# Layer 1 input side: the strong experts' folded input bias moved from PE bias matmuls to per-partition DVE adds on the hidden sums

A Trainium2 kernel in raw Bass, reviewed for correctness before it was run.

## The reference

~~~python
import numpy as np
import jax
import jax.numpy as jnp
def _softmax(x, axis=-1):
    return jax.nn.softmax(x, axis=axis)
def _gelu(x):
    return jax.nn.gelu(x, approximate=True)
def _silu(x):
    return jax.nn.silu(x)
def _sigmoid(x):
    return jax.nn.sigmoid(x)
def _layernorm(x, axis=-1, eps=1e-05):
    m = jnp.mean(x, axis=axis, keepdims=True)
    v = jnp.var(x, axis=axis, keepdims=True)
    return (x - m) / jnp.sqrt(v + eps)
def _scatter_add(tgt, idx, src, axis=0):
    return tgt.at[idx].add(src)
def _segment_sum(src, seg, n):
    return jax.ops.segment_sum(src, seg, n)
kernel_name = 'mk_gnn_preln_d4_gnn_r16_dd09b7'
def setup_inputs(seed: int=0):
    np.random.seed(seed)
    _w = jnp.asarray
    def _rec_inputs():
        import jax
        import jax.numpy as jnp
        _gk = jax.random.key(seed)
        x = -0.000202 + 1 * jax.random.normal(jax.random.fold_in(_gk, 1), (6250, 128), jnp.float32)
        _s = jax.random.randint(jax.random.fold_in(_gk, 2), (50000,), 0, 6250, jnp.int32)
        _d = jax.random.randint(jax.random.fold_in(_gk, 3), (50000,), 0, 6250, jnp.int32)
        _loop = jnp.arange(6250, dtype=jnp.int32)
        src = jnp.concatenate([_s, _d, _loop])
        dst = jnp.concatenate([_d, _s, _loop])
        _o = jnp.argsort(dst, stable=True)
        src = src[_o]
        dst = dst[_o]
        edge_type_500 = jax.random.randint(jax.random.fold_in(_gk, 14), (106250,), 0, 500, jnp.int32)
        return (x, src, dst, edge_type_500)
    x, src, dst, edge_type_500 = _rec_inputs()
    def _L0_gnn_setup():
        import jax, jax.numpy as jnp
        import numpy as np
        N_NODES = 3125
        N_EDGES = 37500
        N_RELS = 500
        D = 128
        key = jax.random.key(seed)
        ks = jax.random.split(key, 8)
        h = jax.random.normal(ks[0], (N_NODES, D), dtype=jnp.float32)
        norm = jax.random.uniform(ks[1], (N_NODES, 1), dtype=jnp.float32)
        rel_emb = jax.random.normal(ks[2], (N_RELS, D), dtype=jnp.float32)
        lim = np.sqrt(6.0 / (D + D)) * np.sqrt(2.0)
        W_neighbor = jax.random.uniform(ks[3], (D, D), dtype=jnp.float32, minval=-lim, maxval=lim)
        loop_weight = jax.random.uniform(ks[4], (D, D), dtype=jnp.float32, minval=-lim, maxval=lim)
        edge_src = jax.random.randint(ks[5], (N_EDGES,), 0, N_NODES, dtype=jnp.int64 if jax.config.jax_enable_x64 else jnp.int32)
        edge_dst = jax.random.randint(ks[6], (N_EDGES,), 0, N_NODES, dtype=edge_src.dtype)
        edge_type = jax.random.randint(ks[7], (N_EDGES,), 0, N_RELS, dtype=edge_src.dtype)
        return {'h': h, 'norm': norm, 'rel_emb': rel_emb, 'W_neighbor': W_neighbor, 'loop_weight': loop_weight, 'edge_src': edge_src, 'edge_dst': edge_dst, 'edge_type': edge_type}
    _L0_gnn_all = _L0_gnn_setup()
    _L0_gnn_in = {k: v for k, v in _L0_gnn_all.items() if k in ('rel_emb', 'W_neighbor', 'loop_weight')}
    del _L0_gnn_all
    def _L1_gnn_setup():
        import jax, jax.numpy as jnp
        import numpy as np
        TOPK = 2
        key = jax.random.key(seed)
        ks = jax.random.split(key, 18)
        N, E = (1250, 20000)
        IN, H, OUT, L = (128, 256, 128, 3)
        NW, NS = (4, 4)
        NE = NW + NS
        def w(k, shape, fan):
            return jax.random.normal(k, shape, dtype=jnp.float32) / np.float32(np.sqrt(fan))
        inp = {'x': jax.random.normal(ks[0], (N, IN), dtype=jnp.float32), 'edge_index': jax.random.randint(ks[1], (2, E), 0, N, dtype=jnp.int64), 'W_in': w(ks[2], (IN, H), IN), 'b_in': jnp.zeros((H,), jnp.float32), 'router_W': w(ks[3], (L, 2 * H, NE), 2 * H), 'router_b': jnp.zeros((L, NE), jnp.float32), 'weak_W': w(ks[4], (L, NW, H, H), H), 'weak_b': jnp.zeros((L, NW, H), jnp.float32), 'strong_W1': w(ks[5], (L, NS, H, 2 * H), H), 'strong_b1': jnp.zeros((L, NS, 2 * H), jnp.float32), 'strong_W2': w(ks[6], (L, NS, 2 * H, H), 2 * H), 'strong_b2': jnp.zeros((L, NS, H), jnp.float32), 'conf_W': w(ks[7], (L, H, 1), H), 'conf_b': jnp.zeros((L, 1), jnp.float32), 'W_out': w(ks[8], (H, OUT), H), 'b_out': jnp.zeros((OUT,), jnp.float32)}
        return inp
    _L1_gnn_all = _L1_gnn_setup()
    _L1_gnn_in = {k: v for k, v in _L1_gnn_all.items() if k in ('W_in', 'b_in', 'router_W', 'router_b', 'weak_W', 'weak_b', 'strong_W1', 'strong_b1', 'strong_W2', 'strong_b2', 'conf_W', 'conf_b', 'W_out', 'b_out')}
    del _L1_gnn_all
    def _L2_gnn_setup():
        import jax, jax.numpy as jnp
        import numpy as np
        N_NODES = 3125
        N_EDGES = 50000
        IN_FEAT = 128
        OUT_FEAT = 128
        key = jax.random.key(seed)
        ks = jax.random.split(key, 9)
        s = 1.0 / np.sqrt(IN_FEAT)
        return {'x': jax.random.normal(ks[0], (N_NODES, IN_FEAT), dtype=jnp.float32), 'src': jax.random.randint(ks[1], (N_EDGES,), 0, N_NODES), 'dst': jax.random.randint(ks[2], (N_EDGES,), 0, N_NODES), 'W1': jax.random.uniform(ks[3], (IN_FEAT, OUT_FEAT), jnp.float32, -s, s), 'b1': jax.random.uniform(ks[4], (OUT_FEAT,), jnp.float32, -s, s), 'W2': jax.random.uniform(ks[5], (OUT_FEAT, 1), jnp.float32, -s, s), 'b2': jax.random.uniform(ks[6], (1,), jnp.float32, -s, s), 'W4': jax.random.uniform(ks[7], (IN_FEAT, OUT_FEAT), jnp.float32, -s, s), 'b4': jax.random.uniform(ks[8], (OUT_FEAT,), jnp.float32, -s, s)}
    _L2_gnn_all = _L2_gnn_setup()
    _L2_gnn_in = {k: v for k, v in _L2_gnn_all.items() if k in ('W1', 'b1', 'W2', 'b2', 'W4', 'b4')}
    del _L2_gnn_all
    def _L3_gnn_setup():
        import jax, jax.numpy as jnp
        import numpy as np
        EPS = 1e-12
        NUM_LAYERS = 3
        def _l2norm(v):
            n = jnp.linalg.norm(v, axis=-1, keepdims=True)
            return v / jnp.maximum(n, EPS)
        key = jax.random.key(seed)
        ks = jax.random.split(key, 6)
        N, E, D = (6250, 625000, 128)
        x = jax.random.normal(ks[0], (N, D), dtype=jnp.float32)
        edge_index = jax.random.randint(ks[1], (2, E), 0, N, dtype=jnp.int64)
        Wl = jax.random.normal(ks[2], (NUM_LAYERS, D, D), dtype=jnp.float32) * 0.05
        bl = jax.random.normal(ks[3], (NUM_LAYERS, D), dtype=jnp.float32) * 0.05
        Wr = jax.random.normal(ks[4], (NUM_LAYERS, D, D), dtype=jnp.float32) * 0.05
        return {'x': x, 'edge_index': edge_index, 'Wl': Wl, 'bl': bl, 'Wr': Wr}
    _L3_gnn_all = _L3_gnn_setup()
    _L3_gnn_in = {k: v for k, v in _L3_gnn_all.items() if k in ('Wl', 'bl', 'Wr')}
    del _L3_gnn_all
    return {'x': x, 'src': src, 'dst': dst, 'edge_type_500': edge_type_500, 'L0_gnn_rel_emb': _L0_gnn_in['rel_emb'], 'L0_gnn_W_neighbor': _L0_gnn_in['W_neighbor'], 'L0_gnn_loop_weight': _L0_gnn_in['loop_weight'], 'L1_gnn_W_in': _L1_gnn_in['W_in'], 'L1_gnn_b_in': _L1_gnn_in['b_in'], 'L1_gnn_router_W': _L1_gnn_in['router_W'], 'L1_gnn_router_b': _L1_gnn_in['router_b'], 'L1_gnn_weak_W': _L1_gnn_in['weak_W'], 'L1_gnn_weak_b': _L1_gnn_in['weak_b'], 'L1_gnn_strong_W1': _L1_gnn_in['strong_W1'], 'L1_gnn_strong_b1': _L1_gnn_in['strong_b1'], 'L1_gnn_strong_W2': _L1_gnn_in['strong_W2'], 'L1_gnn_strong_b2': _L1_gnn_in['strong_b2'], 'L1_gnn_conf_W': _L1_gnn_in['conf_W'], 'L1_gnn_conf_b': _L1_gnn_in['conf_b'], 'L1_gnn_W_out': _L1_gnn_in['W_out'], 'L1_gnn_b_out': _L1_gnn_in['b_out'], 'L2_gnn_W1': _L2_gnn_in['W1'], 'L2_gnn_b1': _L2_gnn_in['b1'], 'L2_gnn_W2': _L2_gnn_in['W2'], 'L2_gnn_b2': _L2_gnn_in['b2'], 'L2_gnn_W4': _L2_gnn_in['W4'], 'L2_gnn_b4': _L2_gnn_in['b4'], 'L3_gnn_Wl': _L3_gnn_in['Wl'], 'L3_gnn_bl': _L3_gnn_in['bl'], 'L3_gnn_Wr': _L3_gnn_in['Wr']}
def reference(x, src, dst, edge_type_500, L0_gnn_rel_emb, L0_gnn_W_neighbor, L0_gnn_loop_weight, L1_gnn_W_in, L1_gnn_b_in, L1_gnn_router_W, L1_gnn_router_b, L1_gnn_weak_W, L1_gnn_weak_b, L1_gnn_strong_W1, L1_gnn_strong_b1, L1_gnn_strong_W2, L1_gnn_strong_b2, L1_gnn_conf_W, L1_gnn_conf_b, L1_gnn_W_out, L1_gnn_b_out, L2_gnn_W1, L2_gnn_b1, L2_gnn_W2, L2_gnn_b2, L2_gnn_W4, L2_gnn_b4, L3_gnn_Wl, L3_gnn_bl, L3_gnn_Wr):
    import jax
    import jax.numpy as jnp
    def _L0_gnn_ref(h, norm, rel_emb, W_neighbor, loop_weight, edge_src, edge_dst, edge_type):
        import jax, jax.numpy as jnp
        import numpy as np
        N_NODES = 3125
        N_EDGES = 37500
        N_RELS = 500
        D = 128
        loop_message = h @ loop_weight
        relation = rel_emb[edge_type]
        node = h[edge_src]
        msg = (node + relation) @ W_neighbor
        agg = jax.ops.segment_sum(msg, edge_dst, num_segments=h.shape[0])
        node_repr = agg * norm
        node_repr = jax.nn.relu(node_repr + loop_message)
        return node_repr
    def _L1_gnn_ref(x, edge_index, W_in, b_in, router_W, router_b, weak_W, weak_b, strong_W1, strong_b1, strong_W2, strong_b2, conf_W, conf_b, W_out, b_out):
        import jax, jax.numpy as jnp
        import numpy as np
        TOPK = 2
        N = x.shape[0]
        L = router_W.shape[0]
        src = edge_index[0]
        dst = edge_index[1]
        deg = jax.ops.segment_sum(jnp.ones(src.shape, x.dtype), dst, num_segments=N)
        deg = jnp.clip(deg, 1.0)[:, None]
        h = x @ W_in + b_in
        rows = jnp.arange(N)[:, None]
        for l in range(L):
            agg = jax.ops.segment_sum(h[src], dst, num_segments=N) / deg
            logits = jnp.concatenate([h, agg], axis=-1) @ router_W[l] + router_b[l]
            vals, idx = jax.lax.top_k(logits, TOPK)
            gates = jax.nn.softmax(vals, axis=-1)
            gate_dense = jnp.zeros_like(logits).at[rows, idx].set(gates)
            weak = jax.nn.relu(jnp.einsum('nh,ehf->nef', agg, weak_W[l]) + weak_b[l])
            sh = jax.nn.relu(jnp.einsum('nh,ehf->nef', agg, strong_W1[l]) + strong_b1[l])
            strong = jnp.einsum('nef,efh->neh', sh, strong_W2[l]) + strong_b2[l]
            experts = jnp.concatenate([weak, strong], axis=1)
            moe = jnp.einsum('ne,neh->nh', gate_dense, experts)
            conf = jax.nn.sigmoid(h @ conf_W[l] + conf_b[l])
            h = h + conf * moe
        return h @ W_out + b_out
    def _L2_gnn_ref(x, src, dst, W1, b1, W2, b2, W4, b4):
        import jax, jax.numpy as jnp
        import numpy as np
        N_NODES = 3125
        N_EDGES = 50000
        IN_FEAT = 128
        OUT_FEAT = 128
        n_nodes = x.shape[0]
        theta = x[dst] - x[src]
        w = jax.nn.sigmoid(jax.nn.relu(theta @ W1 + b1) @ W2 + b2)
        w_theta = w * theta
        agg = jax.ops.segment_sum(w_theta, dst, num_segments=n_nodes)
        indeg = jax.ops.segment_sum(jnp.ones((dst.shape[0], 1), x.dtype), dst, num_segments=n_nodes)
        return agg + indeg * (x @ W4 + b4)
    def _L3_gnn_ref(x, edge_index, Wl, bl, Wr):
        import jax, jax.numpy as jnp
        import numpy as np
        EPS = 1e-12
        NUM_LAYERS = 3
        def _l2norm(v):
            n = jnp.linalg.norm(v, axis=-1, keepdims=True)
            return v / jnp.maximum(n, EPS)
        N = x.shape[0]
        src = edge_index[0]
        dst = edge_index[1]
        ones = jnp.ones((dst.shape[0], 1), dtype=x.dtype)
        cnt = jax.ops.segment_sum(ones, dst, num_segments=N)
        denom = jnp.maximum(cnt, 1.0)
        for i in range(NUM_LAYERS):
            msg = x[src]
            agg = jax.ops.segment_sum(msg, dst, num_segments=N) / denom
            agg = _l2norm(agg)
            out = agg @ Wl[i].T + bl[i]
            out = out + _l2norm(x) @ Wr[i].T
            x = jax.nn.relu(out) if i != NUM_LAYERS - 1 else out
        return x
    edge_index = jnp.stack([src, dst])
    deg = jnp.maximum(jax.ops.segment_sum(jnp.ones(dst.shape, jnp.float32), dst, num_segments=6250), 1.0)
    deg_isqrt = deg ** (-0.5)
    h = jnp.maximum(_layernorm(x, axis=-1), 0.0)
    x = x + _L0_gnn_ref(h, deg_isqrt[:, None], L0_gnn_rel_emb, L0_gnn_W_neighbor, L0_gnn_loop_weight, src, dst, edge_type_500)
    h = jnp.maximum(_layernorm(x, axis=-1), 0.0)
    x = x + _L1_gnn_ref(h, edge_index, L1_gnn_W_in, L1_gnn_b_in, L1_gnn_router_W, L1_gnn_router_b, L1_gnn_weak_W, L1_gnn_weak_b, L1_gnn_strong_W1, L1_gnn_strong_b1, L1_gnn_strong_W2, L1_gnn_strong_b2, L1_gnn_conf_W, L1_gnn_conf_b, L1_gnn_W_out, L1_gnn_b_out)
    h = jnp.maximum(_layernorm(x, axis=-1), 0.0)
    x = x + _L2_gnn_ref(h, src, dst, L2_gnn_W1, L2_gnn_b1, L2_gnn_W2, L2_gnn_b2, L2_gnn_W4, L2_gnn_b4)
    h = jnp.maximum(_layernorm(x, axis=-1), 0.0)
    x = x + _L3_gnn_ref(h, edge_index, L3_gnn_Wl, L3_gnn_bl, L3_gnn_Wr)
    return x
_drawn_inputs = setup_inputs
def setup_inputs(seed=0):
    import zlib
    import numpy as np
    out = dict(_drawn_inputs(seed))
    spreads = {'L1_gnn_b_in': (0.0, 0.1),
     'L1_gnn_router_b': (0.0, 0.1),
     'L1_gnn_weak_b': (0.0, 0.328),
     'L1_gnn_strong_b1': (0.0, 0.391),
     'L1_gnn_strong_b2': (0.0, 0.333),
     'L1_gnn_conf_b': (0.0, 0.567),
     'L1_gnn_b_out': (0.0, 0.1)}
    factors = {'L2_gnn_W1': 3.103,
     'L2_gnn_b1': 28.223,
     'L3_gnn_Wl': 8.0,
     'L3_gnn_bl': 8.0,
     'L3_gnn_Wr': 8.0}
    for name, (base, spread) in spreads.items():
        noise = np.random.default_rng([zlib.crc32(name.encode()), seed]).standard_normal(out[name].shape)
        drawn = base * np.exp(spread * noise) if base else spread * noise
        out[name] = jnp.asarray(drawn.astype(out[name].dtype))
    for name, factor in factors.items():
        out[name] = (out[name] * factor).astype(out[name].dtype)
    return out
~~~

## The kernel before

This version passed the check below.

Parts that the change does not touch are left out, as marked.

~~~python
import concourse.bass as bass
from concourse import mybir
from contextlib import ExitStack, contextmanager
N = 6250
E = 106250
D = 128
H = 256
RELS = 500
NE = 8
NW = 4
P = 128
GROUP = 4
WIN = 64
RING = 16
HALF = RING // 2
GROUPS = RING // GROUP
TILES = -(-E // P)
TURNS = -(-TILES // RING)
PERIOD = (4, 4, 4, 5)
PERIODS = 11
STEP_GROUPS = (6,) + PERIOD * PERIODS + (4, 4, 4, 3)
STEPS = len(STEP_GROUPS)
FIRST_GROUP = [sum(STEP_GROUPS[:i]) for i in range(STEPS + 1)]
assert FIRST_GROUP[STEPS] == TURNS * GROUPS
ROW = GROUP * P
SETS = -(-E // (ROW * P))
TCOLS = SETS * P * GROUP
GCOLS = SETS * P
NB = -(-N // P) + 1
SPARE_BLOCK = NB - 1
NPAD = NB * P
SPARE = SPARE_BLOCK * P
LAST = N // P
LASTN = N - LAST * P
REL_BLOCKS = -(-RELS // P)
NODE_BLOCKS = NB - 1
TINY = 16
TINY_BLOCKS = NODE_BLOCKS * P // TINY
LANES = 3
FINE = 32
CHUNKS = 7
BLOCKS_PER_CHUNK = NODE_BLOCKS // CHUNKS
HALF_COLS = BLOCKS_PER_CHUNK * P // 2
BATCH = 7
HELD = 4
FIELDS = 6
TYPE_COLS = 4 * TINY
LANE_TARGETS = ((0, 11), (3, 16), (10, 16))
PRODUCTS_FROM = 2
UNITS = 7
SHEETS = 4
ROW_UNITS = 3
WORKED_PARTS = 3
EARLY = 2
AHEAD = 3
BESIDE = 2
STAGED = 3
WORKED = 2
FIRST_BLOCKS = 4
ROWS_AHEAD = 2
FAR = 1e6
LN_EPS = 1e-5
L2_EPS = 1e-12
LEAST = 1e-35
FP = mybir.dt.float32
F16 = mybir.dt.float16
B16 = mybir.dt.bfloat16
PARTS = 3
LAST_GROUP = TURNS * GROUPS - 1
YH = 2 * D
FR = mybir.dt.float32r
I32 = mybir.dt.int32
U32 = mybir.dt.uint32
ALU = mybir.AluOpType
ACT = mybir.ActivationFunctionType
AX = mybir.AxisListType
# ... lines 77 to 105 left out
class Maker:
    def __init__(self, eng, mine, i):
        self.eng, self.mine, self.i, self.next = eng, mine, i, 0
    def done(self, name, ins, wait=False):
        assert self.mine.names[self.next] == name, (self.mine.names[self.next], name)
        self.next += 1
# ... lines 112 to 120 left out
def gnn_kernel(nc, t, out):
    ctx = ExitStack()
    with ctx:
        def sb(name, shape, dt=FP):
            return ctx.enter_context(nc.sbuf_tensor(name, shape, dt))
        def dram(name, shape, dt=FP):
            return nc.dram_tensor(name, shape, dt, kind="Internal").ap()
        bank = [ctx.enter_context(nc.semaphore(f"signal{k}")) for k in range(32)]
        gathered = [ctx.enter_context(nc.semaphore(f"gathered{k}")) for k in range(RING)]
# ... lines 130 to 132 left out
        def sbuf(name, shape, dt=FP):
            uses[0] += 1
            return nc.sbuf_tensor(f"{name}_{uses[0]}", shape, dt)
        def psum(name, shape):
            uses[0] += 1
            return nc.psum_tensor(f"{name}_{uses[0]}", shape, FP)
# ... lines 139 to 175 left out
        big = wide.enter_context(nc.sbuf_tensor("big", [P, 2, 10288], FP))
        types = wide.enter_context(nc.sbuf_tensor("types", [P, TCOLS], FP))
# ... lines 178 to 369 left out
        def edge_pass(table, width, work, edge_net=None, prologue=None):
            n_sums = width // D
            rounds = nc.values_load(more[0:1, 0:1], min_val=0, max_val=NPAD // WIN) + 1
            with ExitStack() as tmp:
# ... lines 374 to 397 left out
                def programs(block, sems, loop):
# ... lines 399 to 456 left out
                    BANKS_FREE = 2
# ... lines 458 to 470 left out
                    def _(act):
# ... lines 472 to 487 left out
                        def tile(i, k):
                            g, q = divmod(k, GROUP)
                            if edge_net and q == 0:
# ... lines 491 to 496 left out
                                nc.scalar.activation(weight[:, g % 2, :], dot[:, g % 2, :], ACT.Sigmoid,
                                                     bias=b2).then_inc(sem["weight_done"], 1)
                        if loop == "edges":
                            if edge_net:
# ... lines 501 to 587 left out
                    def _(pe):
                        def tile_sum(ap, lhs, rhs, first, last=False):
                            return nc.tensor.matmul(ap, lhs, rhs, start=first, stop=last, skip_group_check=True)
                        def hidden_net(i, k):
# ... lines 592 to 659 left out
        class Work:
            LATE = False
            BEGIN = 0
# ... lines 663 to 685 left out
            def part(self, eng, i, b, added):
                for e, f in ((nc.tensor, self.on_pe), (nc.scalar, self.on_act), (nc.vector, self.on_dve), (nc.sync, self.on_sp)):
                    if e is eng:
# ... lines 689 to 691 left out
                        yield from f(eng, Maker(eng, self.results(eng)[0], i), i, b, added)
            def late_part(self, eng, i, b, routed=False):
                for e, f in ((nc.tensor, self.late_pe), (nc.scalar, self.late_act), (nc.vector, self.late_dve),
                             (nc.sync, self.late_sp)):
# ... lines 696 to 706 left out
            def fold_act(self, act):
                yield RING
            def fold_dve(self, dve):
                yield RING
            def folded(self, eng):
# ... lines 712 to 722 left out
            def stored(self, m, stores):
                m.apart()
                for dst, src in stores:
                    m.eng.dma_start(dst, src).then_inc(self.sem["block_out"], 16)
            def finish(self, m, n):
                m.eng.wait_ge(self.sem["block_out"], m.i * (16 * n) + (16 * n + 16))
                m.apart()
                m.eng.sem_inc(self.sem["finished"], 1)
            CUT = " cut0 left cut1 cut2"
# ... lines 732 to 736 left out
            NORM_DVE = "stats meanvar var_eps rstd shift"
            NORM_ACT = "norm_root h_row"
# ... lines 739 to 756 left out
        class Layer0(Work):
            PE = "agg_w deg_col h_t h_wl"
            ACT = "sums_in cleared deg_root norm_root h_row"
            DVE = ("deg_sb deg1 recip rdeg norm scaled_agg h_t_sb joined new_x "
# ... lines 761 to 783 left out
            def on_act(self, act, m, i, b, added):
# ... lines 785 to 796 left out
                yield from self.norm_act(m, s["x"][:, :], s["st"], s["h2"][:, :], 8)
            def on_dve(self, dve, m, i, b, added):
                s, p = self.b
                col = s["col"]
# ... lines 801 to 838 left out
        class Layer1(Work):
            LATE = True
            LOADS = 3
            ROUTED = "logits"
            ROUTE = "agg biased0 logits_sb top topi topf diff neg_conf biased1 plus1 recips gate0 gate1 pick0 pick1 gates "
            PE = "h_t weak0 logits weak1 up0 up1 down0 up2 down1 up3"
            ACT = "cleared h_t_sb relu_w0 exps relu_w1 relu0 relu1 relu2 relu3"
            DVE = ROUTE + "down_b0 down_b1 down_b2 down_b3 mix0 mix1 mix2 mix3 mix4 mix5"
            PE_LATE = "down2 down3"
            ACT_LATE = ""
            DVE_LATE = "mix6 next_row" + Work.CUT
# ... lines 850 to 890 left out
            def relu_weak(self, m, q):
                m.need(self.dve, f"biased{q}")
                both = self.b[0]["weak"][:, 2 * q:2 * q + 2, :]
                m.done(f"relu_w{q}", nc.scalar.activation(both, both, ACT.Relu))
            def relu_strong(self, m, e):
                s, p = self.b
                m.need(self.pe, f"up{e}")
# ... lines 898 to 906 left out
            def on_act(self, act, m, i, b, added):
                yield from self.route_act(act, m, b)
                for e, at in enumerate((6, 8, 11, 14)):
                    yield at
                    self.relu_strong(m, e)
            def mix(self, m, name, out, expert, e, so_far):
                m.done(name, nc.vector.scalar_tensor_tensor(out=out, in0=expert, scalar=self.b[0]["gate"][:, e:e + 1],
                                                            in1=so_far, op0=ALU.mult, op1=ALU.add), wait=True)
# ... lines 915 to 920 left out
            def before_gates(self, dve, m):
                pass
            def route_dve(self, dve, m, b, added):
                s, p = self.b
                col = s["col"]
# ... lines 926 to 963 left out
                m.done("gates", nc.vector.tensor_tensor(s["gate"][:, :], s["g1"][:, :], s["g2"][:, :], ALU.add), wait=True)
            def on_dve(self, dve, m, i, b, added):
                s, p = self.b
                row = s["row"][:, :]
                yield from self.route_dve(dve, m, b, added)
                yield 7
                dve.wait_ge(self.sem["block_out"], i * 32 + 16)
                for e in range(NW):
                    self.mix(m, f"down_b{e}", row, self.w["down_b"][:, e, :], NW + e, row if e else s["h"][:, :])
# ... lines 973 to 985 left out
            def down(self, m, e):
# ... lines 987 to 990 left out
                m.done(f"down{e}", ins)
            def up(self, m, e):
                s, p, w = *self.b, self.w
                if e in (0, 3):
# ... lines 995 to 998 left out
                for j in range(4):
                    for k in range(2):
                        ins = nc.tensor.matmul(p["hid"][:, bank_at, j * P:(j + 1) * P], w["s1"][:, k, e, j * P:(j + 1) * P],
                                               s["agg"][:, k, :], start=(k == 0), stop=(k == 1))
                m.done(f"up{e}", ins)
            def route_pe(self, pe, m, routed):
                s, p = self.b
# ... lines 1006 to 1016 left out
                m.done("h_t", ins)
                def weak(q):
                    m.need_before(self.act, f"relu{q + 1}")
                    hid = p["hid"][:, q, :]
                    for k in range(2):
                        ins = nc.tensor.matmul(hid, s["agg"][:, k, :],
                                               w["weak"][:, k, 2 * q:2 * q + 2, :].rearrange("p e f -> p (e f)"), start=(k == 0),
                                               stop=(k == 1))
                    m.done(f"weak{q}", ins)
                m.need(self.dve, "agg")
                if self.in_pass:
                    pe.wait_ge(self.sem["large_loaded"], w["large"])
                weak(0)
                yield 3
                m.need(self.act, "h_t_sb")
# ... lines 1032 to 1035 left out
                m.done("logits", ins)
                weak(1)
            def on_pe(self, pe, m, i, b, added):
                yield 2
                yield from self.route_pe(pe, m, "logits_sb")
                yield 5
                self.up(m, 0)
                yield 6
                self.up(m, 1)
                yield 8
                if self.in_pass:
# ... lines 1047 to 1050 left out
                yield 9
                self.up(m, 2)
                yield 11
                m.need(self.act, "relu1")
                m.need_before(self.dve2, "next_row")
                self.down(m, 1)
                yield 13
                self.up(m, 3)
            def late_pe(self, pe, m, i, b, routed):
                m.need(self.act, "relu2")
                m.need(self.dve, "mix4")
                self.down(m, 2)
                yield 1
                m.need(self.act, "relu3")
                m.need(self.dve, "mix5")
                self.down(m, 3)
            def late_sp(self, sp, m, i, b):
                s, _ = self.b
                m.need(self.dve2, "next_row")
                self.stored(m, [(rows_of(rows256[self.nxt], b), s["row"][:, :])])
                m.need(self.dve2, "cut2")
                self.stored(m, [(rows_of(parts256[self.nxt], b), s["cut"][:, :])])
                if not self.in_pass:
                    sp.wait_ge(self.sem["block_out"], i * 32 + 48)
                    sp.nop(nofuse=True)
                yield RING
            def leave(self, eng, blocks):
                if eng is nc.sync:
                    eng.wait_ge(self.sem["block_out"], blocks * 32 + 16)
                    eng.nop(nofuse=True)
            def late_act(self, act, m, i, b):
                yield RING
            def late_dve(self, dve, m, i, b):
                s, p = self.b
                row = s["row"][:, :]
                yield 1
                m.need(self.pe2, "down2")
                self.mix(m, "mix6", row, p["y"][:, 0, 0:H], NW + 2, row)
                yield 2
                m.need(self.pe2, "down3")
                self.mix(m, "next_row", row, p["y"][:, 1, 0:H], NW + 3, row)
                self.cut_dve(m, row, s["left"][:, :], [s["cut"][:, c * H:(c + 1) * H] for c in range(PARTS)])
        class Layer1In(Layer1):
            LOADS = 2
            ROUTED = "h_in"
            FOLD_ACT = 1 + 2 + NW
            FOLD_DVE = 1 + 1 + 2 + NW
            S1_AT, WEAK_AT, ROUTER_AT = 0, NW * 2 * H, NW * 3 * H
            BIASES = ROUTER_AT + NE + 1
            ROUTE = ("agg has_edges biased0 logits_sb top topi topf diff neg_conf h_sum biased1 plus1 recips gate0 gate1 "
                     "pick0 pick1 gates ")
            PE = "h_t weak0 logits h_in weak1 up0 up1 down0 up2 down1 up3"
            DVE = ROUTE + "down_b0 down_b1 down_b2 down_b3 mix0 mix1 mix2 mix3 mix4 mix5"
            def __init__(self, nxt, w, w_in, b_in):
                super().__init__(None, nxt, w)
                self.w_in, self.b_in = w_in, b_in
            def buffers(self, tmp):
                s = {n: tmp.enter_context(sbuf(n, sh)) for n, sh in
                     (("h", [P, H]), ("ht", [P, P]), ("agg", [P, P]), ("rdeg", [P, P]), ("lg", [P, NE + 1]),
                      ("top", [P, 8]), ("topf", [P, 2]), ("col", [P, 8]), ("ecol", [P, 2]), ("g1", [P, NE]),
                      ("g2", [P, NE]), ("gate", [P, NE]), ("row", [P, H]), ("left", [P, H]), ("above0", [PARTS, 1]),
                      ("above1", [PARTS, 1]))}
                at = NW * H
                s["weak"] = big[:, 1, 0:at].rearrange("p (e f) -> p e f", e=NW)
                s["strong"] = big[:, 1, at:at + 8 * P].rearrange("p (a k j) -> p a k j", a=2, k=4)
                at += 8 * P
                s["rest"] = big[0:PARTS, 1, at:at + 2 * H]
                s["piece"] = big[0:PARTS, 1, at + 2 * H:at + 3 * H].bitcast(B16)
                s["bias"] = big[0:PARTS, 1, at + 3 * H:at + 3 * H + -(-self.BIASES // 2)].bitcast(B16)[:, 0:self.BIASES]
                s["topi"] = tmp.enter_context(sbuf("topi", [P, 8], U32))
                s["hp"] = tmp.enter_context(sbuf("hp", [P, PARTS * D], B16))
                s["has"] = tmp.enter_context(sbuf("has", [PARTS, P], B16))
                s["cut"] = tmp.enter_context(sbuf("cut", [P, PARTS * H], B16))
                p = {"hid": tmp.enter_context(psum("hid", [P, 3, 512])), "y": tmp.enter_context(psum("y", [P, 2, 512])),
                     "misc": tmp.enter_context(psum("misc", [P, 512]))}
                p["route"] = p["misc"][:, 0:H]
                return s, p
            def raw(self, n, a):
                w = self.w
                if n < 2:
                    return w["weak"][:, a, 2 * n:2 * n + 2, :].rearrange("p e f -> p (e f)")
                return w["s1"][:, a, n - 2, :]
            def fold_pe(self, pe):
                s, p, w = *self.b, self.w
                one = [0]
                def done(ins):
                    ins.then_inc(self.sem["fold_pe"], 1)
                def weights(n):
                    if n >= 3:
                        pe.wait_ge(self.sem["fold_act"], n - 1)
                    for a in range(2):
                        ins = nc.tensor.matmul(p["hid"][:, n % 3, :], w["turned_in"][:, a, :], self.raw(n, a),
                                               start=(a == 0), stop=(a == 1))
                    done(ins)
                def biases(n):
                    if n >= 2:
                        pe.wait_ge(self.sem["fold_dve"], n)
                    for a in range(2):
                        ins = nc.tensor.matmul(p["y"][0:PARTS, n % 2, :], w["turned_in"][:, 2 + a, 0:PARTS], self.raw(n, a),
                                               start=(a == 0), stop=(a == 1))
                    done(ins)
                for a in range(2):
                    nc.tensor.transpose(p["misc"][:, a * P:(a + 1) * P], self.w_in[:, a * P:(a + 1) * P], ident[:, :])
                for a in range(2):
                    ins = nc.tensor.transpose(p["misc"][:, (2 + a) * P:(3 + a) * P], self.b_in[:, a * P:(a + 1) * P], ident[:, :])
                done(ins)
                pe.wait_ge(self.sem["fold_act"], 1)
                for n in range(2 + NW):
                    yield 1 + 2 * n
                    weights(n)
                    biases(n)
                yield 14
                pe.wait_ge(self.sem["small_loaded"], w["small"])
                for to, lhs, at in ((0, 0, 0), (16, 0, 2), (32, 2, 0)):
                    for a in range(2):
                        ins = nc.tensor.matmul(p["misc"][:, to:to + NE + 1], w["turned_in"][:, lhs + a, :], w["router"][:, at + a, :],
                                               start=(a == 0), stop=(a == 1))
                pe.wait_ge(self.sem["fold_dve"], 2 + NW)
                for a in range(2):
                    ins = nc.tensor.matmul(p["y"][0:PARTS, 0, 0:NE + 1], w["turned_in"][:, 2 + a, 0:PARTS], w["router"][:, 2 + a, :],
                                           start=(a == 0), stop=(a == 1))
                done(ins)
            def fold_act(self, act):
                s, p, w = *self.b, self.w
                act.wait_ge(self.sem["fold_pe"], 1)
                nc.scalar.copy(w["turned_in"], p["misc"].rearrange("p (a j) -> p a j", j=P)).then_inc(self.sem["fold_act"], 1)
                for n in range(2 + NW):
                    yield 2 + 2 * n
                    act.wait_ge(self.sem["fold_pe"], 2 * n + 2)
                    to = w["weak_in"][:, 2 * n:2 * n + 2, :].rearrange("p e f -> p (e f)") if n < 2 else w["s1_in"][:, n - 2, :]
                    nc.scalar.copy(to, p["hid"][:, n % 3, :]).then_inc(self.sem["fold_act"], 1)
            def fold_dve(self, dve):
                s, p, w = *self.b, self.w
                own = Chain(dve, self.sem["fold_own"])
                col = iota_col0[0:PARTS, :]
                own(nc.vector.tensor_scalar(s["above0"][:, :], col, 1.0, -1.0, ALU.is_ge, ALU.mult))
                own(nc.vector.tensor_scalar(s["above1"][:, :], col, 2.0, -1.0, ALU.is_ge, ALU.mult))
                def cut_rows(value, at):
                    n = value.shape[1]
                    piece, rest = s["piece"][:, 0:n], s["rest"][:, 0:n]
                    own(nc.vector.tensor_copy(piece, value))
                    own(nc.vector.scalar_tensor_tensor(out=rest, in0=piece, scalar=s["above0"][:, :], in1=value,
                                                       op0=ALU.mult, op1=ALU.add))
                    own(nc.vector.tensor_copy(piece, rest))
                    own(nc.vector.scalar_tensor_tensor(out=rest, in0=piece, scalar=s["above1"][:, :], in1=rest,
                                                       op0=ALU.mult, op1=ALU.add))
                    nc.vector.tensor_copy(s["bias"][:, at:at + n], rest).then_inc(self.sem["fold_dve"], 1)
                dve.sem_inc(self.sem["fold_dve"], 1)
                for n in range(2 + NW):
                    yield 2 + 2 * n
                    dve.wait_ge(self.sem["fold_pe"], 2 * n + 3)
                    cut_rows(p["y"][0:PARTS, n % 2, :], (self.WEAK_AT if n < 2 else self.S1_AT - 4 * H) + n * 2 * H)
                yield 15
                dve.wait_ge(self.sem["fold_pe"], 2 * (2 + NW) + 2)
                dve.wait_ge(self.sem["small_loaded"], w["small"])
                own(nc.vector.tensor_copy(w["router_in"][:, :, :], p["misc"][:, 0:32].rearrange("p (t j) -> p t j", t=2)[:, :, 0:NE + 1]))
                own(nc.vector.tensor_tensor(w["router_b_in"][:, :], p["misc"][:, 32:32 + NE + 1], w["router_b"][:, :], ALU.add))
                cut_rows(p["y"][0:PARTS, 0, 0:NE + 1], self.ROUTER_AT)
            def folded(self, eng):
                eng.wait_ge(self.sem["fold_act"], self.FOLD_ACT)
                eng.wait_ge(self.sem["fold_dve"], self.FOLD_DVE)
            def on_sp(self, sp, m, i, b, added):
                s, _ = self.b
                m.need_before(self.dve, "logits_sb")
                self.loads(m, [(s["rdeg"][:, :], bcast_vec(rdeg_dram[bass.ds(b * P, P)])), (s["hp"][:, :], rows_of(parts128[1], b))])
                yield RING
            def route_act(self, act, m, b):
                s, p = self.b
                yield 1
                b = b()
                m.need(self.dve, "agg")
                m.apart()
                m.done("cleared", nc.scalar.copy(acc[:, 0, bass.ds(b * P, P)], zeros[:, :]))
                yield 2
                m.need(self.pe, "h_t")
                m.done("h_t_sb", nc.scalar.copy(s["ht"][:, :], p["misc"][:, 0:P]))
                yield 3
                self.relu_weak(m, 0)
                yield 5
                m.need(self.dve, "neg_conf")
                m.done("exps", nc.scalar.activation(s["ecol"][:, :], s["col"][:, 0:2], ACT.Exp))
                self.relu_weak(m, 1)
                if self.in_pass:
                    act.wait_ge(self.sem["small_loaded"], self.w["small"])
            def aggregate(self, m, b):
                s = self.b[0]
                m.done("agg", nc.vector.tensor_tensor(s["agg"][:, :], acc[:, 0, bass.ds(b * P, P)], s["rdeg"][:, :], ALU.mult))
                m.done("has_edges", nc.vector.tensor_scalar(s["has"][:, :], s["rdeg"][0:PARTS, :], 0.0, None, ALU.is_gt))
            def before_gates(self, dve, m):
                s, p = self.b
                m.need(self.pe, "h_in")
                m.done("h_sum", nc.vector.tensor_tensor(s["h"][:, :], p["misc"][:, H:2 * H], self.b_in, ALU.add))
            def router_bias(self, dve):
                if self.in_pass:
                    self.folded(dve)
                return self.w["router_b_in"][:, :]
            def up(self, m, e):
                s, p, w = *self.b, self.w
                if e in (0, 3):
                    m.need_before(self.act, "relu3") if e == 0 else m.need(self.act, "relu0")
                else:
                    m.need(self.dve, f"biased{e - 1}")
                bank_at = (2, 0, 1, 2)[e]
                for j in range(4):
                    at = self.S1_AT + e * 2 * H + j * P
                    nc.tensor.matmul(p["hid"][:, bank_at, j * P:(j + 1) * P], s["bias"][:, at:at + P], s["has"][:, :],
                                     start=(j == 0), stop=False, skip_group_check=True)
                for j in range(4):
                    ins = nc.tensor.matmul(p["hid"][:, bank_at, j * P:(j + 1) * P], w["s1_in"][:, e, j * P:(j + 1) * P],
                                           s["agg"][:, :], start=False, stop=True, skip_group_check=True)
                m.done(f"up{e}", ins)
            def route_pe(self, pe, m, routed):
                s, p = self.b
                w = self.w
                if self.in_pass:
                    self.folded(pe)
                self.loaded(m, 2)
                m.need_before(self.dve, "h_sum")
                for c in range(PARTS):
                    ins = nc.tensor.matmul(p["misc"][:, 0:P], s["hp"][:, c * D:(c + 1) * D], w["ident16"],
                                           start=(c == 0), stop=(c == PARTS - 1))
                m.done("h_t", ins)
                def weak_bias(q):
                    m.need_before(self.act, f"relu{q + 1}")
                    at = self.WEAK_AT + q * 2 * H
                    nc.tensor.matmul(p["hid"][:, q, :], s["has"][:, :], s["bias"][:, at:at + 2 * H], start=True, stop=False)
                def weak(q):
                    m.done(f"weak{q}", nc.tensor.matmul(p["hid"][:, q, :], s["agg"][:, :],
                                                        w["weak_in"][:, 2 * q:2 * q + 2, :].rearrange("p e f -> p (e f)"),
                                                        start=False, stop=True))
                m.need(self.dve, "has_edges")
                weak_bias(0)
                weak_bias(1)
                weak(0)
                yield 3
                m.need(self.act, "h_t_sb")
                logits = p["misc"][:, 0:NE + 1]
                nc.tensor.matmul(logits, s["has"][:, :], s["bias"][:, self.ROUTER_AT:self.BIASES], start=True, stop=False)
                nc.tensor.matmul(logits, s["ht"][:, :], w["router_in"][:, 0, :], start=False, stop=False)
                m.done("logits", nc.tensor.matmul(logits, s["agg"][:, :], w["router_in"][:, 1, :], start=False, stop=True))
                m.done("h_in", nc.tensor.matmul(p["misc"][:, H:2 * H], s["ht"][:, :], self.w_in, start=True, stop=True))
                weak(1)
        class Layer1Out(Layer1):
            FOLDS = NW + 1
            PE = "h_t weak0 logits weak1 up0 up1 down0 up2 row_t down1 up3 h_out"
            ACT = "cleared h_t_sb relu_w0 exps relu_w1 relu0 relu1 relu2 row_t_sb relu3"
            DVE = Layer1.ROUTE + "mix0 mix1 mix2 mix3 down_b0 down_b1 down_b2 down_b3 mix4 mix5 with_row"
            PE_LATE = "down2 down3 h2_t h2_w"
            ACT_LATE = "norm_root h_row h2_t_sb"
            DVE_LATE = "mix6 mix7 new_x " + Work.NORM_DVE + " next_y y_b1" + Work.CUT + " next_h"
            def __init__(self, cur, w, last):
                super().__init__(cur, None, w)
                self.last = last
            def buffers(self, tmp):
                s, p = super().buffers(tmp)
                s |= {n: tmp.enter_context(sbuf(n, sh)) for n, sh in
                      (("rt", [P, 2, P]), ("x", [P, D]), ("st", [P, 12]), ("hn", [P, D]), ("hnt", [P, P]), ("u", [P, D]),
                       ("part", [P, D]), ("yh", [P, YH]))}
                return s, p
            def fold_banks(self, n):
                return self.b[1]["hid" if n % 2 == 0 else "y"]
            def fold_pe(self, pe):
                s, p, w = *self.b, self.w
                def turned(n):
                    bank = self.fold_banks(n)
                    for a in range(2):
                        for k in range(4):
                            src = (w["s2"][:, k, n, a * P:(a + 1) * P] if n < NW else
                                   w["down_b"][:, k, a * P:(a + 1) * P])
                            ins = nc.tensor.transpose(bank[:, a, k * P:(k + 1) * P], src, ident[:, :])
                    ins.then_inc(self.sem["fold_pe"], 1)
                def product(n):
                    pe.wait_ge(self.sem["fold_act"], n + 1)
                    if n:
                        pe.wait_ge(self.sem["fold_dve"], n)
                    for k in range(4):
                        for a in range(2):
                            ins = nc.tensor.matmul(p["hid"][:, 2, k * D:(k + 1) * D], w["turned"][:, n % 2, a, k * P:(k + 1) * P],
                                                   self.last["w_out"][:, a, :], start=(a == 0), stop=(a == 1))
                    ins.then_inc(self.sem["fold_pe"], 1)
# ... lines 1331 to 1341 left out
            def fold_act(self, act):
                w = self.w
                for n in range(self.FOLDS):
# ... lines 1345 to 1349 left out
                    ins.then_inc(self.sem["fold_act"], 1)
            def fold_dve(self, dve):
                w = self.w
                for n in range(self.FOLDS):
# ... lines 1354 to 1356 left out
                    nc.vector.tensor_copy(w["down_b_out"] if n == NW else w["s2_out"][:, :, n, :], made
                                          ).then_inc(self.sem["fold_dve"], 1)
            def folded(self, eng):
                eng.wait_ge(self.sem["fold_dve"], self.FOLDS)
            def on_act(self, act, m, i, b, added):
                s, p = self.b
# ... lines 1363 to 1370 left out
                self.relu_strong(m, 3)
            def on_dve(self, dve, m, i, b, added):
                s, p = self.b
                row, part = s["row"][:, :], s["part"][:, :]
# ... lines 1375 to 1450 left out
            def late_sp(self, sp, m, i, b):
                s, _ = self.b
                sp.wait_ge(self.sem["block_out"], i * 48 + 16)
                sp.nop(nofuse=True)
                sp.dma_start(s["x"][:, :], rows_of(x_rows, b)).then_inc(self.sem["late_in"], 16)
# ... lines 1456 to 1460 left out
                if not self.in_pass:
                    sp.wait_ge(self.sem["block_out"], i * 48 + 64)
                    sp.nop(nofuse=True)
                yield RING
            def leave(self, eng, blocks):
                if eng is nc.sync:
                    eng.wait_ge(self.sem["block_out"], blocks * 48 + 16)
                    eng.nop(nofuse=True)
            def late_act(self, act, m, i, b):
# ... lines 1470 to 1480 left out
            def late_dve(self, dve, m, i, b):
# ... lines 1482 to 1501 left out
                m.need(self.pe2, "h2_w")
                dve.wait_ge(self.sem["block_out"], i * 48 + 16)
                m.done("next_y", nc.vector.tensor_copy(s["yh"][:, 0:D], p["misc"][:, 0:D]))
                m.done("y_b1", nc.vector.tensor_tensor(s["u"][:, :], p["misc"][:, 0:D], self.last["b1"], ALU.add), wait=True)
                self.cut_dve(m, s["u"][:, :], s["left"][:, 0:D], [s["cut"][:, c * D:(c + 1) * D] for c in range(PARTS)])
                m.done("next_h", nc.vector.tensor_copy(s["yh"][:, D:H], s["hn"][:, :]))
        class Layer2(Work):
            BEGIN = 4
            PE = "agg_t w_col h_t h_w4"
            ACT = "sums_in cleared norm_root h_row"
            DVE = "w_sb h_t_sb part0 part1 part2 new_x " + Work.NORM_DVE
# ... lines 1513 to 1529 left out
            def on_act(self, act, m, i, b, added):
# ... lines 1531 to 1539 left out
                yield from self.norm_act(m, s["x"][:, :], s["st"], s["h2"][:, :], 14)
            def on_dve(self, dve, m, i, b, added):
                s, p = self.b
                yield 8
# ... lines 1544 to 1709 left out
        def first_layer(block_base, column_of, places, begin, embp, wn, wl):
# ... lines 1711 to 1720 left out
            with ExitStack() as tmp:
# ... lines 1722 to 1760 left out
                with phase(nc, bank, *names) as (block, sems):
# ... lines 1762 to 1790 left out
                    def _(sp):
# ... lines 1792 to 1811 left out
                        def store(h):
# ... lines 1813 to 1815 left out
                            yield 5
                            sp.wait_ge(by_dve.sem, by_dve.at("rdeg", h))
                            with nc.allow_non_contiguous_dma("a number of each node"):
                                sp.dma_start(rdeg_dram[nodes].rearrange("(b p) -> p b", p=P),
# ... lines 1820 to 2017 left out
                    def _(pe):
                        def sum_of(ap, lhs, rhs, first, last):
                            return nc.tensor.matmul(ap, lhs, rhs, start=first, stop=last, skip_group_check=True)
                        def window(w):
                            k = w % 2
                            pe.wait_ge(hot_done, w + 1)
                            if w >= 2:
                                pe.wait_ge(evicted, w - 1)
                            def counts(j, lo, hi, first=False, last=False):
                                at = cut_at[j] - LANE_TARGETS[j][0] * NODE_BLOCKS
                                to = lo // (TINY // 2) * 512 + lo % (TINY // 2) * NODE_BLOCKS
# ... lines 2029 to 2313 left out
        LAYER_UNITS = 2 * CHUNKS * UNITS
# ... lines 2315 to 2330 left out
        def dense_pass(l, w3, bufs):
# ... lines 2332 to 2351 left out
            with ExitStack() as tmp:
                ps, beside_ps = bufs["ps"], bufs["beside_ps"]
                xt_ps, xw_ps, aw_ps, sq_ps = (tmp.enter_context(psum(n, [P, 512])) for n in ("xt_ps", "xw_ps", "aw_ps", "sq_ps"))
                with phase(nc, bank, *names) as (block, sems):
# ... lines 2356 to 2439 left out
                    def _(act):
# ... lines 2441 to 2467 left out
                        def leave(h):
# ... lines 2469 to 2473 left out
                            act.dma_start(table[nodes, :].rearrange("(b p) d -> p b d", p=P),
                                          row[:, h % 2, 0:len(bs), :]).then_inc(sem[f"stored{h % 2}"], 16)
                            if not last_layer and h < halves - 1:
                                for j, b in enumerate(bs):
# ... lines 2478 to 2791 left out
        def far_rows(table, acc0, tmp, early, beside=None, weights=None):
# ... lines 2793 to 2797 left out
            with ExitStack() as own:
# ... lines 2799 to 2802 left out
                with nc.Fori(0, rounds):
                    with phase(nc, bank, "idx_ready", "hot_ready", "summed", "added", "early_in", "raw_in", "bias_in", "turned",
# ... lines 2805 to 2807 left out
                        def _(sp):
                            if weights:
                                for l in range(3):
                                    sp.dma_start(raw[:, l, 0, :], t["L3_gnn_Wl"][l, :, :]).then_inc(raw_in, 16)
                                    sp.dma_start(raw[:, l, 1, :], t["L3_gnn_Wr"][l, :, :]).then_inc(raw_in, 16)
                            for dst, src in early:
                                sp.dma_start(dst, src).then_inc(early_in, 16)
# ... lines 2815 to 3030 left out
_INS = ['x', 'src', 'dst', 'edge_type_500', 'L0_gnn_rel_emb', 'L0_gnn_W_neighbor', 'L0_gnn_loop_weight',
# ... lines 3032 to 3035 left out
def kernel(**inputs):
# ... lines 3037 to 3042 left out
    for name in _INS:
        a = _np.ascontiguousarray(inputs[name])
        arrays[f"in_{name}"] = a
        handles[name] = nc.dram_tensor(f"in_{name}", a.shape, _mybir.dt.from_np(a.dtype), kind="ExternalInput").ap()
    out = nc.dram_tensor("out_x", (NPAD, D), _mybir.dt.float32, kind="ExternalOutput").ap()
# ... lines 3048 to 3051 left out
~~~

## The change

The input projection is folded into the strong experts' first weights, which leaves a term `b_in @ W1` that applies only to nodes with edges. Three bf16 pieces of that term used to be added by four small bias matmuls per expert. It is now folded once into one value per hidden feature of each expert, `s1_has`. VectorE adds it to the PSUM hidden sums, scaled by a has-edges mask, before ScalarE's relu. This removes sixteen matmuls per block from TensorE and most of the piece-cutting from the fold.

~~~diff
--- before.py
+++ after.py
@@ -1094,23 +1094,23 @@
             LOADS = 2
             ROUTED = "h_in"
             FOLD_ACT = 1 + 2 + NW
             FOLD_DVE = 1 + 1 + 2 + NW
-            S1_AT, WEAK_AT, ROUTER_AT = 0, NW * 2 * H, NW * 3 * H
+            WEAK_AT, ROUTER_AT = 0, NW * H
             BIASES = ROUTER_AT + NE + 1
             ROUTE = ("agg has_edges biased0 logits_sb top topi topf diff neg_conf h_sum biased1 plus1 recips gate0 gate1 "
                      "pick0 pick1 gates ")
             PE = "h_t weak0 logits h_in weak1 up0 up1 down0 up2 down1 up3"
-            DVE = ROUTE + "down_b0 down_b1 down_b2 down_b3 mix0 mix1 mix2 mix3 mix4 mix5"
+            DVE = (ROUTE + "based0 down_b0 down_b1 down_b2 down_b3 based1 mix0 mix1 mix2 mix3 mix4 based2 mix5 based3")
             def __init__(self, nxt, w, w_in, b_in):
                 super().__init__(None, nxt, w)
                 self.w_in, self.b_in = w_in, b_in
             def buffers(self, tmp):
                 s = {n: tmp.enter_context(sbuf(n, sh)) for n, sh in
                      (("h", [P, H]), ("ht", [P, P]), ("agg", [P, P]), ("rdeg", [P, P]), ("lg", [P, NE + 1]),
                       ("top", [P, 8]), ("topf", [P, 2]), ("col", [P, 8]), ("ecol", [P, 2]), ("g1", [P, NE]),
                       ("g2", [P, NE]), ("gate", [P, NE]), ("row", [P, H]), ("left", [P, H]), ("above0", [PARTS, 1]),
-                      ("above1", [PARTS, 1]))}
+                      ("above1", [PARTS, 1]), ("has_all", [P, P]), ("s1_has", [P, NW, 4]))}
                 at = NW * H
                 s["weak"] = big[:, 1, 0:at].rearrange("p (e f) -> p e f", e=NW)
                 s["strong"] = big[:, 1, at:at + 8 * P].rearrange("p (a k j) -> p a k j", a=2, k=4)
                 at += 8 * P
@@ -1144,9 +1144,13 @@
                     done(ins)
                 def biases(n):
                     if n >= 2:
                         pe.wait_ge(self.sem["fold_dve"], n)
-                    for a in range(2):
+                    for j in range(4 if n >= 2 else 0):
+                        for a in range(2):
+                            ins = nc.tensor.matmul(p["y"][:, n % 2, j:j + 1], self.raw(n, a)[:, j * P:(j + 1) * P],
+                                                   w["turned_in"][:, 2 + a, 0:1], start=(a == 0), stop=(a == 1))
+                    for a in range(2 if n < 2 else 0):
                         ins = nc.tensor.matmul(p["y"][0:PARTS, n % 2, :], w["turned_in"][:, 2 + a, 0:PARTS], self.raw(n, a),
                                                start=(a == 0), stop=(a == 1))
                     done(ins)
                 for a in range(2):
@@ -1198,9 +1202,12 @@
                 dve.sem_inc(self.sem["fold_dve"], 1)
                 for n in range(2 + NW):
                     yield 2 + 2 * n
                     dve.wait_ge(self.sem["fold_pe"], 2 * n + 3)
-                    cut_rows(p["y"][0:PARTS, n % 2, :], (self.WEAK_AT if n < 2 else self.S1_AT - 4 * H) + n * 2 * H)
+                    if n < 2:
+                        cut_rows(p["y"][0:PARTS, n % 2, :], self.WEAK_AT + n * 2 * H)
+                    else:
+                        nc.vector.tensor_copy(s["s1_has"][:, n - 2, :], p["y"][:, n % 2, 0:4]).then_inc(self.sem["fold_dve"], 1)
                 yield 15
                 dve.wait_ge(self.sem["fold_pe"], 2 * (2 + NW) + 2)
                 dve.wait_ge(self.sem["small_loaded"], w["small"])
                 own(nc.vector.tensor_copy(w["router_in"][:, :, :], p["misc"][:, 0:32].rearrange("p (t j) -> p t j", t=2)[:, :, 0:NE + 1]))
@@ -1234,8 +1241,9 @@
                     act.wait_ge(self.sem["small_loaded"], self.w["small"])
             def aggregate(self, m, b):
                 s = self.b[0]
                 m.done("agg", nc.vector.tensor_tensor(s["agg"][:, :], acc[:, 0, bass.ds(b * P, P)], s["rdeg"][:, :], ALU.mult))
+                nc.vector.tensor_scalar(s["has_all"][:, :], s["rdeg"][:, :], 0.0, None, ALU.is_gt)
                 m.done("has_edges", nc.vector.tensor_scalar(s["has"][:, :], s["rdeg"][0:PARTS, :], 0.0, None, ALU.is_gt))
             def before_gates(self, dve, m):
                 s, p = self.b
                 m.need(self.pe, "h_in")
@@ -1251,15 +1259,51 @@
                 else:
                     m.need(self.dve, f"biased{e - 1}")
                 bank_at = (2, 0, 1, 2)[e]
                 for j in range(4):
-                    at = self.S1_AT + e * 2 * H + j * P
-                    nc.tensor.matmul(p["hid"][:, bank_at, j * P:(j + 1) * P], s["bias"][:, at:at + P], s["has"][:, :],
-                                     start=(j == 0), stop=False, skip_group_check=True)
+                    ins = nc.tensor.matmul(p["hid"][:, bank_at, j * P:(j + 1) * P], w["s1_in"][:, e, j * P:(j + 1) * P],
+                                           s["agg"][:, :], start=True, stop=True)
+                m.done(f"up{e}", ins)
+            def based(self, m, e):
+                s, p = self.b
+                m.need(self.pe, f"up{e}")
+                if e == 0:
+                    m.need(self.dve, "has_edges")
+                bank_at = (2, 0, 1, 2)[e]
                 for j in range(4):
-                    ins = nc.tensor.matmul(p["hid"][:, bank_at, j * P:(j + 1) * P], w["s1_in"][:, e, j * P:(j + 1) * P],
-                                           s["agg"][:, :], start=False, stop=True, skip_group_check=True)
-                m.done(f"up{e}", ins)
+                    hid = p["hid"][:, bank_at, j * P:(j + 1) * P]
+                    ins = nc.vector.scalar_tensor_tensor(out=hid, in0=s["has_all"][:, :], scalar=s["s1_has"][:, e, j:j + 1],
+                                                         in1=hid, op0=ALU.mult, op1=ALU.add)
+                m.done(f"based{e}", ins)
+            def relu_strong(self, m, e):
+                m.need(self.dve, f"based{e}")
+                super().relu_strong(m, e)
+            def on_dve(self, dve, m, i, b, added):
+                s, p = self.b
+                row = s["row"][:, :]
+                yield from self.route_dve(dve, m, b, added)
+                yield 6
+                self.based(m, 0)
+                yield 7
+                dve.wait_ge(self.sem["block_out"], i * 32 + 16)
+                for e in range(NW):
+                    self.mix(m, f"down_b{e}", row, self.w["down_b"][:, e, :], NW + e, row if e else s["h"][:, :])
+                self.based(m, 1)
+                m.need(self.act, "relu_w0")
+                self.mix(m, "mix0", row, s["weak"][:, 0, :], 0, row)
+                self.mix(m, "mix1", row, s["weak"][:, 1, :], 1, row)
+                yield 8
+                m.need(self.act, "relu_w1")
+                self.mix(m, "mix2", row, s["weak"][:, 2, :], 2, row)
+                self.mix(m, "mix3", row, s["weak"][:, 3, :], 3, row)
+                yield 10
+                m.need(self.pe, "down0")
+                self.mix(m, "mix4", row, p["y"][:, 0, 0:H], NW, row)
+                self.based(m, 2)
+                yield 13
+                m.need(self.pe, "down1")
+                self.mix(m, "mix5", row, p["y"][:, 1, 0:H], NW + 1, row)
+                self.based(m, 3)
             def route_pe(self, pe, m, routed):
                 s, p = self.b
                 w = self.w
                 if self.in_pass:
~~~

## The check

The check is the build for the chip, then a run in the instruction-level simulator with its race detector on. The run must end, and the outputs must be finite and agree with the reference within bounds. The ways it can end:

A. it passes
B. a data race: two accesses to the same memory (SBUF, PSUM or DRAM) that nothing orders, a PSUM bank conflict among them
C. a semaphore race: a wait that different increments can meet, or an increment or clear that is not ordered with a wait and can change what the wait sees
D. deadlock or hang: instructions wait on each other for ever, whether the build finds the cycle, the simulator stops, or the run times out
E. NaN or inf turns up in an output or on the way
F. wrong values: finite, but they differ from the reference by more than the check allows
G. a read of memory that was never written or still holds another tile's data, or an access out of bounds
H. the build refuses the kernel: no space, an operand or instruction that the hardware rules do not allow, or a check of the builder such as low-precision accumulation
I. the chip stops the program with an error

## The review, before the run

**Fold counts.** `fold_pe` reaches 2n+2 after `weights(n)` and 2n+3 after `biases(n)`, and DVE waits for `2 * n + 3`. `fold_dve` gets 1 at the start, one per n for six n, and one from the router cut. That is 8, equal to `FOLD_DVE`. `biases(n)` waits for `fold_dve >= n`, so evictions 0..n-2 are done and bank `n % 2` of `y` is free. The router product waits for 6, which covers n=4, the last user of bank 0.

**Folded column.** `raw(n, a)[:, j*P:(j+1)*P]` is stationary and `turned_in[:, 2 + a, 0:1]` is `b_in` as a column. The output is [128, 1] with hidden feature `j*P + p` on partition p. `hid` has the same layout in `up`. Each column's group closes before the next `start=True`. That clears bits and not data, as the Trainium skill's "PSUM — Partial Sum Buffer" states. All four columns copied by DVE have been written on every partition.

**Bias layout.** `WEAK_AT` is 0 and `ROUTER_AT` is 1024. The weak cuts fill 0..1023 and the router 1024..1032, so `BIASES` = 1033 fits. No shown code still uses `S1_AT`.

**`s1_has` ordering.** DVE writes it in the fold. `router_bias` calls `self.folded(dve)` during the pass, before any `based`.

**`has_all` ordering.** The write carries no increment, but the next DVE instruction, `has_edges`, does. `based(0)` waits with `m.need(self.dve, "has_edges")`. This relies on DVE completing in order, as does the single `done` after four adds in `based`. The reload of `rdeg` waits for the previous `logits_sb`, which is later than both mask reads.

**PSUM banks.** The `up` banks are (2, 0, 1, 2). `based{e}` waits for `up{e}`, and the new `relu_strong` waits for `based{e}`, so PE, DVE and ACT take each bank in turn. `up3` waits for `relu0`. The next block's weak products wait for `relu1` and `relu2`, and its `up0` for `relu3`. The add has only one PSUM tensor input, writes fp32, and starts at partition 0 throughout.

**Result names.** The emitted order is based0, down_b0–3, based1, mix0–3, mix4, based2, mix5, based3. It matches the new `DVE` string, so the assert in `done` holds. Waits by name follow the 32 results per block.

**WAR on `agg` and `has`.** `up` no longer reads `has`. `based3` waits for `up3`, so DVE cannot rewrite `agg` for the next block early.

**Deadlock, the least trusted place.** Waits, with slots:
- DVE 6 waits on `up0` (PE 5), and ACT 6 waits on `based0`.
- PE 8 `down0` waits on `relu0`.
- DVE 7 waits on `up1` (PE 6), ACT 8 on `based1`, and PE 11 `down1` on `relu1`.
- DVE 10 waits on `down0` (PE 8) and `up2` (PE 9).
- DVE 13 waits on `down1` (PE 11) and `up3` (PE 13), and ACT 14 on `based3`.

Following program order, `up3` needs `down1` issued and `relu0`, neither of which needs `based2` or `based3`. The work itself has no cycle. The `block_out` wait before `based1` concerns the previous block's stores, which come from late DVE work at slots 1 and 2.

The zero gap at slot 13 would bite if, before `up3`, PE needed an operand that DVE makes after its own slot-13 part. A common order of tile and part on both engines, or operands made at the start of a group, avoids that. The tile driver is not shown.

**Numerics.** A direct fp32 bias replaces three bf16 pieces. The mask `rdeg > 0` is the same, broadcast to 128 partitions.

**Space.** `has_all` and `s1_has` add 512 + 64 bytes per partition outside `big`. The remaining room is not visible.

A 82%, B 4%, C 1%, D 6%, E 1%, F 2%, G 1%, H 3%, I 0%.

Forecast: A

## The result

The version failed with a data race.

~~~text
RaceCondition: Single-core race (core 0)
WRITE(has_all_97) without proper synchronization with prior op READ(has_all_97) which is DVE instruction #2307, but this WRITE is only synchronized with DVE instructions through #2303.
Prior Instruction I-22051 : DVE TensorScalarPtr out=[dt.float32@hid_103_set+1408:[[1536, 128], [1, 128]]] in=[dt.float32@has_all_97_set:[[128, 128], [1, 128]], dt.float32@s1_has_98_set+15:[[16, 128], [1, 1]], dt.float32@hid_103_set+1408:[[1536, 128], [1, 128]]] op0=AluOpType.mult reverse0=False op1=AluOpType.add reverse1=False apply_transpose=False is_tensor_scalar_addr=False is_scalar_tensor_tensor=True is_tensor_tensor_scan=False negate_second_output=False  update:S[signal6]++1
Current Instruction I-22060 : DVE TensorScalarPtr out=[dt.float32@has_all_97_set:[[128, 128], [1, 128]]] in=[dt.float32@rdeg_84_set:[[128, 128], [1, 128]], 0] op0=AluOpType.is_gt reverse0=False op1=AluOpType.bypass reverse1=False apply_transpose=False is_tensor_scalar_addr=False is_scalar_tensor_tensor=False is_tensor_tensor_scan=False negate_second_output=False 
~~~

## The repair

A later version passed the same check. Against the failing version:

~~~diff
--- before.py
+++ after.py
@@ -1236,18 +1236,19 @@
                 yield 5
                 m.need(self.dve, "neg_conf")
                 m.done("exps", nc.scalar.activation(s["ecol"][:, :], s["col"][:, 0:2], ACT.Exp))
                 self.relu_weak(m, 1)
                 if self.in_pass:
                     act.wait_ge(self.sem["small_loaded"], self.w["small"])
             def aggregate(self, m, b):
                 s = self.b[0]
                 m.done("agg", nc.vector.tensor_tensor(s["agg"][:, :], acc[:, 0, bass.ds(b * P, P)], s["rdeg"][:, :], ALU.mult))
+                m.need_before(self.dve, "based3")
                 nc.vector.tensor_scalar(s["has_all"][:, :], s["rdeg"][:, :], 0.0, None, ALU.is_gt)
                 m.done("has_edges", nc.vector.tensor_scalar(s["has"][:, :], s["rdeg"][0:PARTS, :], 0.0, None, ALU.is_gt))
             def before_gates(self, dve, m):
                 s, p = self.b
                 m.need(self.pe, "h_in")
                 m.done("h_sum", nc.vector.tensor_tensor(s["h"][:, :], p["misc"][:, H:2 * H], self.b_in, ALU.add))
             def router_bias(self, dve):
                 if self.in_pass:
                     self.folded(dve)
~~~

## Why

**The fault.** The change adds a mask buffer that VectorE both writes and reads. `aggregate` writes it once per block:

`nc.vector.tensor_scalar(s["has_all"][:, :], s["rdeg"][:, :], 0.0, None, ALU.is_gt)`

`based` reads it as `in0=s["has_all"][:, :]`, in four instructions for each of four experts. There is one copy of `has_all`, so the next block's write must wait for this block's last read. Nothing in the change makes it wait.

**Reading the message.** The prior instruction's scalar is `s1_has_98_set+15`. A partition holds four columns per expert, so 15 = 3·4 + 3, that is e = 3, j = 3. The output offset is 1408 = 2·512 + 3·128, bank 2 and j = 3, which agrees with `(2, 0, 1, 2)[e]`. This is the last add of `based3`. It carries `update:S[signal6]++1` because `m.done(f"based{e}", ins)` marks only the last of the four.

The current instruction writes `has_all_97` from `rdeg_84` with `is_gt`. That is the mask write of a following call of `aggregate`.

The read is DVE #2307, and the write is ordered only through #2303. The gap of four fits the four adds of `based3`. #2303 would then be `mix5`, which `mix` finishes with `wait=True`; that identification is an inference.

**Order of events.** At the end of `on_dve`, VectorE issues `mix5`, then the four adds of `based3`. They waited for `up3`, but no VectorE wait follows on their own completion. The next block's `agg` and then the `has_all` write are issued behind them.

The checker does not count program order between these two VectorE instructions as completion, so it reports a write over bytes that may still be read. ScalarE does wait, through `m.need(self.dve, f"based{e}")` in `relu_strong`, but that orders ScalarE only. A path back to VectorE exists through `relu3`, `down3` and `next_row`, in the late part. The message shows that it had not yet ordered this write.

**Why the old code had no such pair.** The old mask `has` is written by VectorE and read by matmuls on TensorE, so its reuse goes through cross-engine waits. The new mask is read by the engine that writes it, and its last read is later than every other VectorE step of the block's main part.

**The repair.** One line does it:

`m.need_before(self.dve, "based3")`

It stands just before the mask write and makes VectorE wait for the previous block's `based3`. The increment sits on the fourth add. The repaired version keeps a single increment for each group of four and passes, so the checker takes it to cover the three before it and the earlier experts' adds.

This is a real ordering wait, so it cures the race rather than hiding it. No other line changed. The write after read is the whole fault that the check found, and the read after write, where `based(0)` waits on `has_edges`, needed no further wait.

**Not settled.** The code that calls `aggregate` and the body of `need_before` are left out, so the block in which the race was found is not counted here. Double-buffering `has_all` by block would be another way; not run.

## On a chip

Nothing shown demonstrates harm on a chip: the Trainium skill's "VectorE: DVE Perf Modes" says the pipeline drain does not make a same-engine read-after-write safe, but it measures no write-after-read between two instructions, and here `agg` stands between the read and the write. By the reference every real node has a self loop, so the masks of successive blocks could differ only in columns that hold no real node, if `rdeg` is zero there, and that would bound the damage.

## The review in hindsight

The forecast was A, with 4% on B. The step that fell short is "**WAR on `agg` and `has`.**" It lists two buffers whose readers are on TensorE and omits `has_all`, the new buffer of the change, whose last reader is `based3` on VectorE itself.

The "**`has_all` ordering.**" entry checks, for the mask itself, only the read after the write, and adds "This relies on DVE completing in order". The checker accepts that where a semaphore is waited on, as at `m.need(self.dve, "has_edges")`. It gives nothing to a write that follows `based3` with no wait. The entry's remark on the reload of `rdeg` guards the mask's source, not the mask.

The code showed the need. `mix` passes `wait=True`, and `based` waits on `has_edges` from its own engine, so VectorE does not order itself here. Asking who last reads `has_all` and which VectorE wait precedes its next write leads to `self.based(m, 3)` as the last line of `on_dve`, and to a mask write in `aggregate` with no wait of its own.

Deadlock was named the least trusted place. The repaired version adds one more wait and still runs to the end.

## What to carry to other kernels

When a change moves the reader of a buffer onto the engine that writes it, look for two waits: one from write to read, and one from the last read to the next trip's write. Program order on one engine did not satisfy the race detector for the second; a wait on a completion increment of that same engine did. For each new single-copy buffer, name its last reader in the trip and find the wait that covers that reader's completion and that the next writer executes before it writes.
